# A change to a kernel

A Trainium2 kernel in raw Bass. Each change is traced through the code before it is run; then its result is given, and at the end why.

## The inputs

The reference program's inputs, by name, type and shape:

~~~text
x: float32 [8, 1024, 512]
ctx_512: float32 [8, 64, 256]
g_xattn: float32 [1]
g_ffn: float32 [1]
L0_xattn_Wq: float32 [512, 512]
L0_xattn_bq: float32 [512]
L0_xattn_Wk: float32 [256, 512]
L0_xattn_bk: float32 [512]
L0_xattn_Wv: float32 [256, 512]
L0_xattn_bv: float32 [512]
L0_xattn_Wo: float32 [512, 512]
L0_xattn_bo: float32 [512]
L0_ffn_ternary_weight: int32 [512, 512]
L0_ffn_bias: float32 [512]
L0_ffn_act_scale: float32 []
~~~

## The kernel

This version passes the check below. Parts that the changes do not touch are left out, as marked.

~~~python
from contextlib import ExitStack
import concourse.bass as bass
from concourse import mybir
P = 128
D = 512
HEADS = 16
DK = D // HEADS
B, L, KEYS, DI = 8, 1024, 64, 256
GT = 512
T = GT // P
G = B * L // GT
GPB = L // GT
C = D // P
HPC = P // DK
PAIRS = HEADS // 2
CI = DI // P
VW = 2 * DK + 2
WSCALE = 16.0
PSCALE_LN = 6 * 0.6931471805599453
SSCALE = WSCALE * WSCALE
SM_SCALE = float(DK) ** -0.5 / SSCALE
EPS = 1e-5
# ... lines 23 to 32 stand in the diff
I32 = mybir.dt.int32
ALU = mybir.AluOpType
# ... lines 35 to 37 left out
G0, G1 = G - 2, G - 1
B1 = G1 // GPB
def has(g):
    return not isinstance(g, int) or 0 <= g < G
def build(nc, x, ctx_in, g_x, g_f, wq, bq, wk, bk, wv, bv, wo, bo, wt, bias, act_scale, out):
    x_g = x.rearrange("b (g p t) d -> (b g) p t d", g=GPB, p=P)
    out_g = out.rearrange("b (g p t) d -> (b g) p t d", g=GPB, p=P)
    with ExitStack() as ctx:
        def sb(name, shape, dt):
            return ctx.enter_context(nc.sbuf_tensor(name, shape, dt))
        def sem(name):
            return ctx.enter_context(nc.semaphore(name))
        ps_score = ctx.enter_context(nc.psum_tensor("ps_score", [P, 2, 1024], F32))
        ps_proj = ctx.enter_context(nc.psum_tensor("ps_proj", [P, 2, 512], F32))
        ps_tr = ctx.enter_context(nc.psum_tensor("ps_tr", [P, 2, 512], F32))
        x_in = sb("x_in", [P, 2, T, D], F32)
        res = sb("res", [P, 2, T, D], F32)
# ... lines 55 to 66 stand in the diff
        rden = sb("rden", [P, T, HEADS], F32)
        att = sb("att", [P, T, D], F32)
        attT_hi = sb("attT_hi", [P, C, GT], F16)
        attT_lo = sb("attT_lo", [P, C, GT], F16)
        y = sb("y", [P, T, D], F32)
        yq = sb("yq", [P, T, D], BF16)
# ... lines 73 to 85 left out
        wq_hi = sb("wq_hi", [P, C, D], F16)
        wq_lo = sb("wq_lo", [P, C, D], F16)
        wo_hi = sb("wo_hi", [P, C, D], F16)
        wo_lo = sb("wo_lo", [P, C, D], F16)
# ... lines 90 to 102 stand in the diff
        bqk_c = sb("bqk_c", [P, 2, C], F32)
        bqk16 = sb("bqk16", [P, 2, C], F32)
        bv_c = sb("bv_c", [P, C], F32)
        bo_b = sb("bo_b", [P, D], F32)
        bias_b = sb("bias_b", [P, D], F32)
        sc_in = sb("sc_in", [P, 3], F32)
        gate = sb("gate", [P, 2], F32)
# ... lines 110 to 112 left out
        wk32 = pT_lo[:, 0:4, :].bitcast(F32).rearrange("p a b -> p (a b)").rearrange("p (k n) -> p k n", k=CI)
        wv32 = pT_lo[:, 4:8, :].bitcast(F32).rearrange("p a b -> p (a b)").rearrange("p (k n) -> p k n", k=CI)
        wt32 = pT_hi[:, :, :].bitcast(I32).rearrange("p a b -> p (a b)").rearrange("p (k n) -> p k n", k=C)
        ctx32 = p32[:, 0, :].rearrange("p (r n) -> p r n", r=C)
        bv_hi, bv_lo = (p32[:, 1, i:i + 256].bitcast(F16).rearrange("p (k n) -> p k n", k=C) for i in (0, 256))
        ctxT_hi = attT_hi[:, 0:CI, :]
        ctxT_lo = attT_hi[:, CI:C, :]
# ... lines 120 to 127 stand in the diff
        ctx_loaded, wk_loaded, wv_loaded, wq_loaded, wo_loaded, wt_loaded = (
# ... lines 129 to 143 stand in the diff
        kv_projected, kv_hi_ready, kv_split = (sem(n) for n in ("kv_projected", "kv_hi_ready", "kv_split"))
        wtb_ready, wt_transposed, wt_ready = (sem(n) for n in ("wtb_ready", "wt_transposed", "wt_ready"))
        biases_ready, bias_ready = sem("biases_ready"), sem("bias_ready")
        st1_done, mv1_done, ve1_done, rstd1_done, ln1_done = (
            sem(n) for n in ("st1_done", "mv1_done", "ve1_done", "rstd1_done", "ln1_done"))
# ... lines 149 to 158 stand in the diff
        att_transposed, attT_hi_ready, attT_ready = (
            sem(n) for n in ("att_transposed", "attT_hi_ready", "attT_ready"))
        res_biased, wo_done, x1_ready = sem("res_biased"), sem("wo_done"), sem("x1_ready")
        nmean2_done, sq2_done, ve2_done, rstd2_done, a2_done, ln2_done = (
            sem(n) for n in ("nmean2_done", "sq2_done", "ve2_done", "rstd2_done", "a2_done", "ln2_done"))
        y_ready, yq_ready = sem("y_ready"), sem("yq_ready")
        y_rounded, yqT_ready = sem("y_rounded"), [sem("yqT_ready0"), sem("yqT_ready1")]
# ... lines 166 to 172 stand in the diff
        @block.sync
        def _(sp):
            sp.sem_inc(x_loaded[0], 16)
# ... lines 176 to 179 left out
            sp.dma_start(wk32, wk.rearrange("(k p) n -> p k n", p=P)).then_inc(wk_loaded, 16)
# ... lines 181 to 185 left out
            for dst, src in ((bv_c[:, :], bv),
# ... lines 187 to 191 left out
                sp.dma_start(dst, src).then_inc(small_loaded, 16)
            for slot in range(2):
                sp.sem_inc(out_stored[slot], 16)
            def transpose_xn(g, slot, halves=(0, 1)):
                for n in halves:
                    sp.wait_ge(xn_split, T * g + 2 * n + 2)
                    sp.sem_inc(split_seen, 1)
                    tiles = slice(2 * n, 2 * n + 2)
                    sp.dma_start(xnT[:, slot, tiles, :, :, :].rearrange("p t h c n -> p (t h c) n"),
                                 xn_hilo[:, tiles, :, :].rearrange("p t h d -> p (t h d)"),
                                 transpose=True).then_inc(xnT_ready, 16)
            def transpose_yq(g, n):
                sp.wait_ge(yq_ready, 2 * g + n + 1)
                sp.sem_inc(split_seen, 1)
# ... lines 206 to 239 stand in the diff
                    sp.dma_start(x_in[:, 1 - slot, :, :], x_g[s + 3]).then_inc(x_loaded[1 - slot], 16)
# ... lines 241 to 260 stand in the diff
            sp.dma_start(wt32, wt.rearrange("(k p) n -> p k n", p=P)).then_inc(wt_loaded, 16)
# ... lines 262 to 295 stand in the diff
            sp.dma_start(res[:, 1, :, :], x_g[G1]).then_inc(res_loaded[1], 16)
            transpose_yq(G0, 0)
# ... lines 298 to 302 left out
            sp.dma_start(out_g[G0], res[:, 0, :, :]).then_inc(out_stored[0], 16)
            for n in range(2):
                sp.wait_ge(out_ready, T * G1 + 2 * n + 2)
                sp.dma_start(out_g[G1][:, 2 * n:2 * n + 2, :],
                             res[:, 1, 2 * n:2 * n + 2, :]).then_inc(out_stored[1], 16)
# ... lines 308 to 310 left out
        def _(pe):
            def split_mm(dst, pairs, k0, k1):
                for n, (lhsT, rhs) in enumerate(pairs):
                    last = pe.matmul(dst, lhsT, rhs, start=k0 and n == 0, stop=k1 and n == len(pairs) - 1)
                return last
            def project_q(g, s, slot, c, ks=range(C)):
                if ks[0] > 0:
                    pass
                elif c >= 2:
                    pe.wait_ge(qT_ready, C * g + c - 1)
                elif has(s - 1):
                    pe.wait_ge(x1_ready, T * (s - 1) + c + 3)
                elif has(g - 1):
                    pe.wait_ge(qT_ready, C * (g - 1) + c + 3)
                if c == 0 and ks[0] == 0:
                    pe.wait_ge(xnT_ready, 32 * (g + 1))
                cs = slice(c * P, (c + 1) * P)
                for k in ks:
                    high, low = (xnT[:, slot, :, i, k, :] for i in range(2))
                    last = split_mm(ps_proj[:, c % 2, :],
                                    ((wq_hi[:, k, cs], high), (wq_hi[:, k, cs], low), (wq_lo[:, k, cs], high)),
# ... lines 332 to 368 stand in the diff
                    pe.wait_ge(att_ready, T * s + t - 1)
                else:
                    pe.wait_ge(p_hi_ready, C * s + t + 3)
                if t == 0:
                    pe.wait_ge(p_ready, (C - 1) * (s + 1))
                    pe.wait_ge(p_last_ready, s + 1)
                    pe.wait_ge(vb_ready, 64 * (b + 1))
                ts = slice(t * P, (t + 1) * P)
                for p in range(PAIRS):
                    col = (p // 4) * 512 + (p % 4) * VW
                    dst = ps_score[:, t % 2, col:col + VW]
                    pe.matmul(dst, pT_hi[:, p, ts], vb_hi[bank][:, p, :], start=True, stop=False)
                    pe.matmul(dst, pT_hi[:, p, ts], vb_lo[bank][:, p, :], start=False, stop=False)
                    last = pe.matmul(dst, pT_lo[:, p, ts], vb_hi[bank][:, p, :], start=False, stop=True)
                last.then_inc(pv_done, 1)
            def transpose_att(s, t):
                if t >= 2:
                    pe.wait_ge(attT_ready, T * s + t - 1)
                else:
                    pe.wait_ge(maxT_ready, s + 1)
# ... lines 389 to 391 left out
                for c in range(C):
                    last = pe.transpose(ps_tr[:, t % 2, c * P:(c + 1) * P], att[:, t, c * P:(c + 1) * P], ident[:, :])
                last.then_inc(att_transposed, 1)
            def project_out(g, s, t):
# ... lines 396 to 398 left out
                ts = slice(t * P, (t + 1) * P)
                for k in range(C):
                    last = split_mm(ps_proj[:, t % 2, :],
                                    ((attT_hi[:, k, ts], wo_hi[:, k, :]), (attT_hi[:, k, ts], wo_lo[:, k, :]),
                                     (attT_lo[:, k, ts], wo_hi[:, k, :])), k == 0, k == C - 1)
                last.then_inc(wo_done, 1)
            def feed_forward(g, s, t):
                if t >= 2:
                    pe.wait_ge(out_ready, T * g + t - 1)
                elif has(s + 1):
                    pe.wait_ge(qT_ready, C * (s + 1) + t + 3)
# ... lines 410 to 412 left out
                for k in range(C):
                    last = pe.matmul(ps_proj[:, t % 2, :], yqT[:, t, k, :], wt_T[:, k, :],
                                     start=k == 0, stop=k == C - 1)
                last.then_inc(ffn_done, 1)
            def step(s, b, slot, bank):
                for t in range(T):
                    if has(s - 1):
# ... lines 420 to 430 stand in the diff
                    project_q(s + 1, s, 1 - slot, 0, range(0, C // 2))
                if has(s):
                    transpose_max(s)
# ... lines 434 to 441 stand in the diff
                    if has(s - 1):
                        feed_forward(s - 1, s, t)
                    if has(s):
                        apply_v(s, b, bank, t)
                    if has(s) and t >= 2:
                        transpose_att(s, t - 2)
            pe.wait_ge(masks_ready, 2)
            pe.wait_ge(ctx_loaded, 16)
            for k in range(CI):
                for r in range(C):
                    last = pe.transpose(ps_score[:, 0, k * 512 + r * P:k * 512 + (r + 1) * P],
                                        ctx32[:, r, k * P:(k + 1) * P], ident[:, :])
            last.then_inc(ctx_transposed, 1)
# ... lines 455 to 463 stand in the diff
                    pairs = (((wk_hi[:, k, cs], ctxT_hi[:, k, :]), (wk_hi[:, k, cs], ctxT_lo[:, k, :]),
                              (wk_lo[:, k, cs], ctxT_hi[:, k, :])) if n < C else
                             ((ctxT_hi[:, k, cs], wv_hi[:, k, :]), (ctxT_hi[:, k, cs], wv_lo[:, k, :]),
                              (ctxT_lo[:, k, cs], wv_hi[:, k, :])))
                    last = split_mm(kv_bank(n), pairs, k == 0, k == CI - 1)
                last.then_inc(kv_projected, 1)
            def transpose_wt(n):
                bank = ps_tr[:, n, :].bitcast(BF16)
                for k in (n, n + 2):
                    for o in range(C):
                        last = pe.transpose(bank[:, (k // 2) * D + o * P:(k // 2) * D + (o + 1) * P],
                                            wtb[:, o, k * P:(k + 1) * P], identb[:, :])
                last.then_inc(wt_transposed, 1)
            def project_bv():
                pe.wait_ge(bv_ready, 1)
                pe.wait_ge(wo_ready, C)
                for k in range(C):
                    last = split_mm(ps_tr[:, 1, :], ((bv_hi[:, k, :], wo_hi[:, k, :]), (bv_hi[:, k, :], wo_lo[:, k, :]),
                                                     (bv_lo[:, k, :], wo_hi[:, k, :])), k == 0, k == C - 1)
                last.then_inc(bv_projected, 1)
# ... lines 484 to 487 left out
                project_q(0, -1, 0, 0, range(k, k + 1))
            for c in range(1, C):
# ... lines 490 to 522 stand in the diff
            score_for_max(G1, B1, 1, 1)
# ... lines 524 to 526 left out
            score_for_max(G1, B1, 1, 2)
            score_for_max(G1, B1, 1, 3)
# ... lines 529 to 539 stand in the diff
                    transpose_att(G1, t - 2)
# ... lines 541 to 554 left out
        def _(act):
            def copy(dst, src, scale=1.0):
                return nc.scalar.activation(dst, src, ACT.Copy, scale=scale)
            def normalise(g, slot, t):
# ... lines 559 to 563 left out
                nc.scalar.activation(xn[:, t % 2, :], x_in[:, slot, t, :], ACT.Identity, scale=rstd1[:, slot, t:t + 1],
                                     bias=nb1[:, slot, t:t + 1]).then_inc(xn_ready, 1)
            def high_xn(g, t):
                if t == 0 and has(g - 1):
                    act.wait_ge(xnT_ready, 32 * g)
                act.wait_ge(xn_ready, T * g + t + 1)
# ... lines 570 to 581 stand in the diff
                    act.wait_ge(p_ready, (C - 1) * s + c - 1)
# ... lines 583 to 595 left out
            def scaled_norm2(g, slot, t):
# ... lines 597 to 599 left out
                elif t == 1 and has(g + 1):
                    act.wait_ge(maxT_ready, g + 2)
# ... lines 602 to 650 left out
            copy(ctxT_hi, ps_score[:, 0, :].rearrange("p (k n) -> p k n", k=CI)).then_inc(ctxT_hi_ready, 1)
# ... lines 652 to 656 left out
            for k in range(C):
                copy(wq_hi[:, k, :], wq32[:, k, :], WSCALE).then_inc(wq_hi_ready, 1)
# ... lines 659 to 662 left out
            copy(wv_hi, wv32, WSCALE).then_inc(wv_hi_ready, 1)
            for t in range(T):
                normalise(1, 1, t)
                high_xn(1, t)
                if t >= 1:
                    high_qT(0, t - 1)
            act.wait_ge(wo_loaded, 16)
# ... lines 670 to 697 stand in the diff
            high_attT(G0, 2)
# ... lines 699 to 723 left out
        def _(dve):
            V = nc.vector
            links = [0]
            def link(ins):
                links[0] += 1
                ins.then_inc(chain, 1)
                dve.wait_ge(chain, links[0])
            def variance(g):
                dve.wait_ge(st1_done, T * (g + 1))
                dve.sem_inc(stats_seen, 1)
                for t in range(T):
                    V.bn_aggr(mv1[:, t, :], st1[:, t, :]).then_inc(mv1_done, 1)
                dve.wait_ge(mv1_done, T * (g + 1))
                V.tensor_scalar(ve1[:, :], mv1[:, :, 1], EPS, None, ALU.add).then_inc(ve1_done, 1)
            def stats1(b1, slot, t):
                if t == 0:
                    dve.wait_ge(x_loaded[slot], 16 * b1)
                V.bn_stats(st1[:, t, :], x_in[:, slot, t, :]).then_inc(st1_done, 1)
            def low_p_last(s):
                dve.wait_ge(p_hi_ready, C * (s + 1))
                V.tensor_tensor(pT_lo[:, PAIRS - 2:PAIRS, :].rearrange("p a n -> p (a n)"), p32[:, (C - 1) % 2, :],
                                pT_hi[:, PAIRS - 2:PAIRS, :].rearrange("p a n -> p (a n)"),
                                ALU.subtract).then_inc(p_last_ready, 1)
            def shift1(g, slot):
                dve.wait_ge(rstd1_done, g + 1)
                for t in range(T):
                    V.tensor_scalar(nb1[:, slot, t:t + 1], mv1[:, t, 0:1], rstd1[:, slot, t:t + 1], -1.0,
# ... lines 751 to 761 stand in the diff
                dve.wait_ge(wo_done, T * g + t + 1)
                V.scalar_tensor_tensor(out=res[:, slot, t, :], in0=ps_proj[:, t % 2, :], scalar=consts[:, 0:1],
                                       in1=res[:, slot, t, :], op0=ALU.mult, op1=ALU.add,
                                       accum_out=sum2[:, t:t + 1]).then_inc(x1_ready, 1)
            def mean2(g, t):
                dve.wait_ge(x1_ready, T * g + t + 1)
                V.tensor_scalar(nmean2[:, t:t + 1], sum2[:, t:t + 1], -1.0 / D, None, ALU.mult).then_inc(nmean2_done, 1)
            def variance2(g, n):
# ... lines 770 to 779 stand in the diff
                                ALU.mult).then_inc(a2_done, 1)
                dve.wait_ge(a2_done, 2 * g + n + 1)
                for t in (2 * n, 2 * n + 1):
                    V.tensor_scalar(nb2[:, t:t + 1], nmean2[:, t:t + 1], a2[:, t:t + 1], None,
                                    ALU.mult).then_inc(ln2_done, 1)
            def round_y(g, t):
                dve.wait_ge(y_ready, T * g + t + 1)
                V.tensor_scalar(yq[:, t, :], ps_tr[:, 1 - t % 2, :], MAGIC, MAGIC, ALU.add,
                                ALU.subtract).then_inc(y_rounded, 1)
            def add_ffn(g, slot, t):
                dve.wait_ge(x1_biased, T * g + t + 1)
                dve.wait_ge(ffn_done, T * g + t + 1)
                V.scalar_tensor_tensor(out=res[:, slot, t, :], in0=ps_proj[:, t % 2, :], scalar=consts[:, 3:4],
                                       in1=res[:, slot, t, :], op0=ALU.mult, op1=ALU.add).then_inc(out_ready, 1)
            def divide(s, t):
# ... lines 795 to 798 left out
                V.reciprocal(den, heads[:, :, :, DK]).then_inc(rden_ready, 1)
                dve.wait_ge(rden_ready, T * s + t + 1)
                V.tensor_tensor(att[:, t, :].rearrange("p (n h d) -> p n h d", n=2, d=DK), heads[:, :, :, 0:DK],
                                den.unsqueeze(3).broadcast_to([P, 2, 8, DK]), ALU.mult).then_inc(att_ready, 1)
            def low_attT(s, t):
                dve.wait_ge(attT_hi_ready, T * s + t + 1)
                cols = slice(t * P, (t + 1) * P)
                V.tensor_tensor(attT_lo[:, :, cols], ps_tr[:, t % 2, :].rearrange("p (c n) -> p c n", c=C),
                                attT_hi[:, :, cols], ALU.subtract).then_inc(attT_ready, 1)
            def step(s, b, slot, bank):
# ... lines 809 to 816 left out
                row_max(s, 2)
# ... lines 818 to 820 left out
                row_max(s, 3)
# ... lines 822 to 829 stand in the diff
                low_qT(s + 1, 0)
                shift2(s - 1, 1)
                if has(s + 3):
                    for t in range(2):
                        stats1(b + (slot + 3) // 2 + 1, 1 - slot, t)
                low_qT(s + 1, 1)
# ... lines 836 to 851 left out
            def low_kv(n):
                dve.wait_ge(kv_hi_ready, n + 1)
                if n < C:
                    V.scalar_tensor_tensor(out=kT_lo[:, n, :], in0=kv_bank(n), scalar=bqk16[:, 1, n:n + 1],
                                           in1=kT_hi[:, n, :], op0=ALU.add, op1=ALU.subtract).then_inc(kv_split, 1)
# ... lines 857 to 862 stand in the diff
            for t in range(T):
                dve.wait_ge(x0_loaded[t // 2], 16)
# ... lines 865 to 870 stand in the diff
            dve.wait_ge(wk_hi_ready, 1)
# ... lines 872 to 893 stand in the diff
                low_weight(wo_lo[:, k, :], wo32[:, k, :], wo_hi[:, k, :]).then_inc(wo_ready, 1)
            low_qT(0, 3)
            for t in range(T):
                stats1(2, 0, t)
            variance(2)
# ... lines 899 to 920 stand in the diff
            V.tensor_scalar(bo_b[:, :], bo_b[:, :], gate[:, 0:1], None, ALU.mult).then_inc(biases_ready, 1)
            for t in range(T):
                stats1(2, 1, t)
            variance(3)
            low_qT(1, 2)
# ... lines 926 to 937 left out
            row_max(G1, 0)
            low_attT(G0, 2)
            row_max(G1, 1)
            low_attT(G0, 3)
            attention_of(G0, 0, 0)
# ... lines 943 to 950 stand in the diff
            round_y(G0, 0)
# ... lines 952 to 983 left out
        def _(pool):
            gp = nc.gpsimd
            def rsqrt1(g, slot):
                pool.wait_ge(ve1_done, g + 1)
                gp.tensor_tensor(rstd1[:, slot, :], ve1[:, :], half[:, :], ALU.pow).then_inc(rstd1_done, 1)
# ... lines 989 to 1013 left out
            def step(s, b, slot, bank):
# ... lines 1015 to 1027 left out
                if has(s + 3):
                    rsqrt1(s + 3, 1 - slot)
# ... lines 1030 to 1032 left out
                for t in range(T):
                    bias_x(s, b, slot, t)
# ... lines 1035 to 1067 stand in the diff
            for c in range(C - 1):
                low_p(0, c)
            rsqrt1(3, 1)
# ... lines 1071 to 1113 left out
~~~

## The check

Each version is built for the chip and then run in the instruction-level simulator with its race detector on. The run must end, and the outputs must be finite and agree with the reference within bounds. A version can fail by a data race, a semaphore race, a deadlock, NaN or inf, wrong values, a read of memory that it has not written, or a refusal by the build. The simulator fills memory that was never written with NaN and refuses most reads of bytes that still belong to an earlier tile.

## Change 1, to the kernel above

~~~diff
--- before.py
+++ after.py
@@ -23,10 +23,7 @@
 QB = 127.0
 MAGIC = 12582912.0
 FMAX = 3.0e38
-Q_MOVES = 16 * 12
-K_MOVES = 16 * 3 * HPC
-Q_HILO_MOVES = 16 * 8
-K_HI_MOVES = 16 * 2 * HPC
+HALF = P // 2
 F32 = mybir.dt.float32
 F16 = mybir.dt.float16
 BF16 = mybir.dt.bfloat16
@@ -55,12 +52,10 @@
         xn = sb("xn", [P, 2, D], F32)
         xn_hilo = sb("xn_hilo", [P, T, 2, D], F16)
         xnT = sb("xnT", [P, 2, T, 2, C, P], F16)
-        qT_hi = sb("qT_hi", [P, C, GT], F16)
-        qT_lo = sb("qT_lo", [P, C, GT], F16)
-        q_hilo = sb("q_hilo", [P, PAIRS, GT], F16)
-        q_max = sb("q_max", [P, PAIRS, GT], F16)
-        nmax = sb("nmax", [P, T, HEADS], BF16)
-        nmaxT = sb("nmaxT", [HEADS, GT], F16)
+        qT_hi = sb("qT_hi", [P, 2, C, GT], F16)
+        qT_lo = sb("qT_lo", [P, 2, C, GT], F16)
+        nmax = sb("nmax", [P, T, P], BF16)
+        nmaxT = sb("nmaxT", [P, GT], F16)
         p32 = sb("p32", [P, 2, 2 * GT], F32)
         pT_hi = sb("pT_hi", [P, PAIRS, GT], F16)
         pT_lo = sb("pT_lo", [P, PAIRS, GT], F16)
@@ -90,13 +85,15 @@
         wt_T = sb("wt_T", [P, C, D], BF16)
         kT_hi = sb("kT_hi", [P, C, B * KEYS], F16)
         kT_lo = sb("kT_lo", [P, C, B * KEYS], F16)
-        v_all = sb("v_all", [P, B, D], F16)
-        kb_hi2 = sb("kb_hi", [P, 2, PAIRS, P], F16)
-        kb_lo2 = sb("kb_lo", [P, 2, PAIRS, P], F16)
+        kd_hi = sb("kd_hi", [P, C, B, 2, KEYS], F16)
+        kd_lo = sb("kd_lo", [P, C, B, 2, KEYS], F16)
+        selector = sb("selector", [P, C, 2, KEYS], F16)
+        own_half = sb("own_half", [P, 2], F32)
+        v2_hi = sb("v2_hi", [P, B // 2, D], F16)
+        v2_lo = sb("v2_lo", [P, B // 2, D], F16)
         vb_hi2 = sb("vb_hi", [P, 2, PAIRS, VW], F16)
         vb_lo2 = sb("vb_lo", [P, 2, PAIRS, VW], F16)
-        kb_hi, kb_lo, vb_hi, vb_lo = ([block_[:, bank, :, :] for bank in range(2)]
-                                      for block_ in (kb_hi2, kb_lo2, vb_hi2, vb_lo2))
+        vb_hi, vb_lo = ([block_[:, bank, :, :] for bank in range(2)] for block_ in (vb_hi2, vb_lo2))
         ident = sb("ident", [P, P], F32)
         identb = sb("identb", [P, P], BF16)
         half = sb("half", [P, T], F32)
@@ -120,8 +117,6 @@
         wk_hi, wk_lo = attT_lo[:, 0:2, :], attT_lo[:, 2:4, :]
         wv_hi, wv_lo = yq[:, 0:2, :].bitcast(F16), yq[:, 2:4, :].bitcast(F16)
         wtb = yqT[:, :, :, :].rearrange("p t c n -> p t (c n)")
-        v2_hi, v2_lo = (res[:, 1, i:i + 2, :].bitcast(F16).rearrange("p a (m n) -> p (a m) n", m=2)
-                        for i in (0, 2))
         x_loaded = [sem("x_loaded0"), sem("x_loaded1")]
         res_loaded = [sem("res_loaded0"), sem("res_loaded1")]
         out_stored = [sem("out_stored0"), sem("out_stored1")]
@@ -129,15 +124,15 @@
             sem(n) for n in ("ctx_loaded", "wk_loaded", "wv_loaded", "wq_loaded", "wo_loaded", "wt_loaded"))
         x0_loaded = [sem("x0_loaded0"), sem("x0_loaded1")]
         bqk_loaded, small_loaded = sem("bqk_loaded"), sem("small_loaded")
-        kb_first, q_first = [sem("kb_first0"), sem("kb_first1")], [sem("q_first0"), sem("q_first1")]
         masks_zeroed, masks_ready, half_ready = sem("masks_zeroed"), sem("masks_ready"), sem("half_ready")
         zeroed, gates_ready, chain = sem("zeroed"), sem("gates_ready"), sem("chain")
+        own_half_ready, selector_zeroed = sem("own_half_ready"), sem("selector_zeroed")
         bqk16_ready, bv_ready, bv_projected = sem("bqk16_ready"), sem("bv_ready"), sem("bv_projected")
         wq_hi_ready, wq_ready, wo_hi_ready, wo_ready = (
             sem(n) for n in ("wq_hi_ready", "wq_ready", "wo_hi_ready", "wo_ready"))
         wk_hi_ready, wk_ready, wv_hi_ready, wv_ready = (
             sem(n) for n in ("wk_hi_ready", "wk_ready", "wv_hi_ready", "wv_ready"))
-        v_moved, split_seen = sem("v_moved"), sem("split_seen")
+        split_seen = sem("split_seen")
         stats_seen, rounded_seen = sem("stats_seen"), sem("rounded_seen")
         ctx_transposed, ctxT_hi_ready, ctxT_ready = (
             sem(n) for n in ("ctx_transposed", "ctxT_hi_ready", "ctxT_ready"))
@@ -149,10 +144,9 @@
         xn_ready, xn_hi_ready, xn_split, xnT_ready = (
             sem(n) for n in ("xn_ready", "xn_hi_ready", "xn_split", "xnT_ready"))
         q_projected, qT_hi_ready, qT_ready = (sem(n) for n in ("q_projected", "qT_hi_ready", "qT_ready"))
-        kb_ready, vb_ready = sem("kb_ready"), sem("vb_ready")
+        kd_hi_ready, kd_lo_ready, vb_ready = sem("kd_hi_ready"), sem("kd_lo_ready"), sem("vb_ready")
         max_scored, max_ready, max_transposed, maxT_ready = (
             sem(n) for n in ("max_scored", "max_ready", "max_transposed", "maxT_ready"))
-        q_placed, max_spread, queries_seen = sem("q_placed"), sem("max_spread"), sem("queries_seen")
         scored, p32_ready, p_hi_ready, p_ready, p_last_ready = (
             sem(n) for n in ("scored", "p32_ready", "p_hi_ready", "p_ready", "p_last_ready"))
         pv_done, rden_ready, att_ready = sem("pv_done"), sem("rden_ready"), sem("att_ready")
@@ -166,7 +160,7 @@
         x1_biased, ffn_done, out_ready = sem("x1_biased"), sem("ffn_done"), sem("out_ready")
         block = ctx.enter_context(nc.Block())
         def kv_bank(n):
-            return ps_score[:, 1 - n % C // 2, n % 2 * 512:(n % 2 + 1) * 512]
+            return ps_score[:, (1 - n // 2) if n < C else (n - C) // 2, n % 2 * 512:(n % 2 + 1) * 512]
         def run_steps(step):
             for s in range(1, LAST_STEP + 1):
                 step(s, s // 2, s % 2, s // 2 % 2)
@@ -206,34 +200,13 @@
                 tiles = slice(2 * n, 2 * n + 2)
                 sp.dma_start(yqT[:, tiles, :, :].rearrange("p t c n -> p (t c) n"),
                              yq[:, tiles, :].rearrange("p t d -> p (t d)"), transpose=True).then_inc(yqT_ready[n], 16)
-            def place_queries(s, n):
-                sp.wait_ge(qT_ready, C * (s + 1) + 2 * n + 2)
-                if has(s):
-                    sp.sem_inc(queries_seen, 1)
-                    sp.wait_ge(scored, C * s + 2 * n + 2)
-                for dst, row, src in QUERY_PARTS:
-                    move_queries(dst, row, src, n, q_placed)
-            QUERY_PARTS = ((q_hilo, 0, qT_hi), (q_hilo, 64, qT_lo), (q_max, 0, qT_hi))
-            def move_queries(dst, row, src, n, placed):
-                for j in range(2):
-                    sp.dma_start(dst[row:row + 64, 4 * n + j:4 * n + j + 3:2, :],
-                                 src[64 * j:64 * j + 64, 2 * n:2 * n + 2, :]).then_inc(placed, 16)
-            def key_parts(bank):
-                return (kb_hi[bank], 0, kT_hi), (kb_hi[bank], 64, kT_hi), (kb_lo[bank], 0, kT_lo)
-            def place_keys(b, bank):
-                for dst, row, src in key_parts(bank):
-                    move_keys(dst, row, src, b, kb_ready)
-            def move_keys(dst, row, src, b, placed):
-                for j in range(HPC):
-                    row_j = row + j % 2 * DK
-                    sp.dma_start(dst[row_j:row_j + DK, j // 2:PAIRS:2, j % 2 * KEYS:(j % 2 + 1) * KEYS],
-                                 src[j * DK:(j + 1) * DK, :, bass.ts(b, KEYS)]).then_inc(placed, 16)
             def place_values(b, bank):
-                for dst, row in ((vb_hi[bank], 0), (vb_lo[bank], KEYS)):
+                rows = slice(b % 2 * KEYS, (b % 2 + 1) * KEYS)
+                for dst, src in ((vb_hi[bank], v2_hi), (vb_lo[bank], v2_lo)):
                     for h in range(2):
                         sp.dma_start(dst[h * KEYS:(h + 1) * KEYS, :, h * (DK + 1):h * (DK + 1) + DK],
-                                     v_all[row:row + KEYS, bass.ts(b, 1), :]
-                                     .rearrange("p o (a e d) -> p (o a) e d", e=2, d=DK)[:, :, h, :]).then_inc(vb_ready, 16)
+                                     src[rows, b // 2, :].rearrange("p (a e d) -> p a e d", e=2, d=DK)[:, :, h, :]
+                                     ).then_inc(vb_ready, 16)
             def step(s, b, slot, bank):
                 if has(s - 1) and has(s + 3):
                     sp.wait_ge(xn_ready, T * (s + 2))
@@ -241,20 +214,14 @@
                 if has(s):
                     sp.wait_ge(out_stored[slot], 16 * (b + 1))
                     sp.dma_start(res[:, slot, :, :], x_g[s]).then_inc(res_loaded[slot], 16)
-                if slot == 1 and has(s + 1):
-                    sp.wait_ge(scored, C * s)
-                    place_keys(b + 1, 1 - bank)
                 if slot == 0 and has(s - 1):
                     sp.wait_ge(pv_done, T * (s - 1))
                     place_values(b, bank)
                 if has(s + 2):
                     transpose_xn(s + 2, slot)
-                for n in range(2):
-                    if has(s - 1):
+                if has(s - 1):
+                    for n in range(2):
                         transpose_yq(s - 1, n)
-                    if has(s + 1):
-                        place_queries(s, n)
-                if has(s - 1):
                     sp.wait_ge(out_ready, T * s)
                     sp.dma_start(out_g[s - 1], res[:, 1 - slot, :, :]).then_inc(out_stored[1 - slot], 16)
             transpose_xn(0, 0)
@@ -262,34 +229,13 @@
             sp.dma_start(wo32, wo.rearrange("(k p) n -> p k n", p=P)).then_inc(wo_loaded, 16)
             sp.wait_ge(xn_ready, T)
             sp.dma_start(x_in[:, 0, :, :], x_g[2]).then_inc(x_loaded[0], 16)
-            sp.wait_ge(zeroed, 6)
-            sp.wait_ge(masks_ready, 4)
-            sp.wait_ge(kv_split, C)
-            for part in key_parts(0)[0:2]:
-                move_keys(*part, 0, kb_first[0])
-            for n in range(2):
-                sp.wait_ge(qT_ready, 2 * n + 2)
-                for part in QUERY_PARTS[0:2]:
-                    move_queries(*part, n, q_first[0])
-                transpose_xn(1, 1, (n,))
+            transpose_xn(1, 1)
             sp.wait_ge(xn_ready, 2 * T)
             sp.dma_start(x_in[:, 1, :, :], x_g[3]).then_inc(x_loaded[1], 16)
-            move_keys(*key_parts(0)[2], 0, kb_first[1])
-            for n in range(2):
-                move_queries(*QUERY_PARTS[2], n, q_first[1])
+            sp.wait_ge(zeroed, 5)
+            sp.wait_ge(kv_split, C + 1)
+            place_values(0, 0)
             sp.wait_ge(kv_split, C + B // 2)
-            for half_n in range(2):
-                for row, src in ((0, v2_hi), (KEYS, v2_lo)):
-                    sp.dma_start(v_all[row:row + KEYS, half_n:B:2, :],
-                                 src[half_n * KEYS:(half_n + 1) * KEYS, :, :]).then_inc(v_moved, 16)
-            sp.wait_ge(kb_first[0], K_HI_MOVES)
-            sp.wait_ge(kb_first[1], K_MOVES - K_HI_MOVES)
-            sp.sem_inc(kb_ready, K_MOVES)
-            sp.wait_ge(q_first[0], Q_HILO_MOVES)
-            sp.wait_ge(q_first[1], Q_MOVES - Q_HILO_MOVES)
-            sp.sem_inc(q_placed, Q_MOVES)
-            sp.wait_ge(v_moved, 64)
-            place_values(0, 0)
             step(0, 0, 0, 0)
             run_steps(step)
             sp.wait_ge(out_stored[1], 16 * (B1 + 1))
@@ -332,37 +278,44 @@
                                     k == 0, k == C - 1)
                 if ks[-1] == C - 1:
                     last.then_inc(q_projected, 1)
-            def score_for_max(s, b, bank, t):
+            def score_for_max(s, b, slot, t):
                 if t >= 2:
                     pe.wait_ge(max_ready, T * s + t - 1)
                 elif has(s - 1):
                     pe.wait_ge(att_ready, T * (s - 1) + t + 3)
-                if t == 0 and has(s - 1):
-                    pe.wait_ge(q_placed, Q_MOVES * (s + 1))
-                    pe.wait_ge(kb_ready, K_MOVES * (b + 1))
-                for p in range(PAIRS):
-                    last = pe.matmul(ps_score[:, t % 2, p * P:(p + 1) * P], q_hilo[:, p, t * P:(t + 1) * P],
-                                     kb_hi[bank][:, p, :], start=True, stop=True)
+                if t == 0:
+                    pe.wait_ge(qT_hi_ready, C * (s + 1))
+                for c in range(C):
+                    for j in range(2):
+                        rows = slice(j * HALF, (j + 1) * HALF)
+                        last = pe.matmul(ps_score[:, t % 2, j * 512 + c * P:j * 512 + (c + 1) * P],
+                                         qT_hi[rows, slot, c, t * P:(t + 1) * P],
+                                         kd_hi[rows, c, b, :, :].rearrange("p e k -> p (e k)"), start=True, stop=True)
                 last.then_inc(max_scored, 1)
             def transpose_max(s):
                 if has(s - 1):
                     pe.wait_ge(attT_ready, T * (s - 1) + 3)
                 pe.wait_ge(max_ready, T * (s + 1))
                 for t in range(T):
-                    last = pe.transpose(ps_tr[:, 0, 0:2 * P].bitcast(BF16)[0:HEADS, t * P:(t + 1) * P],
+                    last = pe.transpose(ps_tr[:, 0, 0:2 * P].bitcast(BF16)[:, t * P:(t + 1) * P],
                                         nmax[:, t, :], identb[:, :])
                 last.then_inc(max_transposed, 1)
-            def score(s, bank, c):
+            def score(s, b, slot, c):
                 if c >= 2:
                     pe.wait_ge(p_hi_ready, C * s + c - 1)
                 else:
                     pe.wait_ge(max_ready, T * s + c + 3)
-                pe.wait_ge(max_spread, C * s + c + 1)
-                for j in range(2):
-                    p = 2 * c + j
-                    dst = ps_score[:, c % 2, j * GT:(j + 1) * GT]
-                    pe.matmul(dst, kb_hi[bank][:, p, :], q_hilo[:, p, :], start=True, stop=False)
-                    last = pe.matmul(dst, kb_lo[bank][:, p, :], q_max[:, p, :], start=False, stop=True)
+                pe.wait_ge(qT_ready, C * s + c + 1)
+                pe.wait_ge(maxT_ready, s + 1)
+                halves = [slice(j * HALF, (j + 1) * HALF) for j in range(2)]
+                keys = [kd[:, c, b, :, :].rearrange("p e k -> p (e k)") for kd in (kd_hi, kd_lo)]
+                terms = ((keys[0], qT_hi[:, slot, c, :]), (keys[0], qT_lo[:, slot, c, :]),
+                         (keys[1], qT_hi[:, slot, c, :]),
+                         (selector[:, c, :, :].rearrange("p e k -> p (e k)"), nmaxT[:, :]))
+                for n, (lhsT, rhs) in enumerate(terms):
+                    for j, rows in enumerate(halves):
+                        last = pe.matmul(ps_score[:, c % 2, j * GT:(j + 1) * GT], lhsT[rows, :], rhs[rows, :],
+                                         start=n == 0, stop=n == len(terms) - 1)
                 last.then_inc(scored, 1)
             def apply_v(s, b, bank, t):
                 if t >= 2:
@@ -420,11 +373,11 @@
                         project_out(s - 1, s, t)
                     if has(s):
                         if t == 0:
-                            score_for_max(s, b, bank, 0)
+                            score_for_max(s, b, slot, 0)
                     if t == 0 and has(s - 1):
                         transpose_att(s - 1, 2)
                     if t < T - 1 and has(s):
-                        score_for_max(s, b, bank, t + 1)
+                        score_for_max(s, b, slot, t + 1)
                     if t == 0 and has(s - 1):
                         transpose_att(s - 1, 3)
                 if has(s + 1):
@@ -434,8 +387,8 @@
                 if has(s + 1):
                     project_q(s + 1, s, 1 - slot, 0, range(C // 2, C))
                 for n in range(2):
-                    score(s, bank, 2 * n)
-                    score(s, bank, 2 * n + 1)
+                    score(s, b, slot, 2 * n)
+                    score(s, b, slot, 2 * n + 1)
                     project_q(s + 1, s, 1 - slot, n + 1)
                 project_q(s + 1, s, 1 - slot, C - 1)
                 for t in range(T):
@@ -455,9 +408,8 @@
             pe.wait_ge(ctxT_ready, 1)
             pe.wait_ge(wk_ready, 1)
             def project_kv(n):
-                if n >= C:
-                    pe.wait_ge(kv_split, n - C + 1)
                 if n == C:
+                    pe.wait_ge(kv_split, C)
                     pe.wait_ge(wv_ready, 1)
                 cs = slice(n % C * P, (n % C + 1) * P)
                 for k in range(CI):
@@ -490,33 +442,33 @@
                 project_q(0, -1, 0, c)
             for n in range(B // 2):
                 project_kv(C + n)
-            pe.wait_ge(wtb_ready, 1)
-            transpose_wt(0)
-            transpose_wt(1)
-            pe.wait_ge(kv_split, C + B // 2)
-            pe.wait_ge(kb_first[0], K_HI_MOVES)
-            pe.wait_ge(q_first[0], Q_HILO_MOVES)
+            pe.wait_ge(kd_hi_ready, 2)
+            pe.wait_ge(kv_split, C + 2)
             score_for_max(0, 0, 0, 0)
+            pe.wait_ge(kv_split, C + 4)
             score_for_max(0, 0, 0, 1)
             project_q(1, 0, 1, 0)
             score_for_max(0, 0, 0, 2)
             score_for_max(0, 0, 0, 3)
             project_q(1, 0, 1, 1)
-            pe.wait_ge(wt_ready, 2)
             transpose_max(0)
             project_bv()
-            pe.wait_ge(q_first[1], Q_MOVES - Q_HILO_MOVES)
-            pe.wait_ge(kb_first[1], K_MOVES - K_HI_MOVES)
-            score(0, 0, 0)
-            score(0, 0, 1)
+            pe.wait_ge(kd_lo_ready, 2)
+            pe.wait_ge(masks_ready, 4)
+            score(0, 0, 0, 0)
+            score(0, 0, 0, 1)
             project_q(1, 0, 1, 2)
-            score(0, 0, 2)
-            score(0, 0, 3)
+            score(0, 0, 0, 2)
+            score(0, 0, 0, 3)
             project_q(1, 0, 1, 3)
             pe.wait_ge(biases_ready, 1)
+            pe.wait_ge(wtb_ready, 1)
+            transpose_wt(0)
+            transpose_wt(1)
             for t in range(T):
                 apply_v(0, 0, 0, t)
                 if t >= 2:
+                    pe.wait_ge(wt_ready, t - 1)
                     transpose_att(0, t - 2)
             run_steps(step)
             score_for_max(G1, B1, 1, 0)
@@ -529,11 +481,11 @@
             project_out(G0, G1, 1)
             transpose_max(G1)
             project_out(G0, G1, 2)
-            score(G1, 1, 0)
-            score(G1, 1, 1)
+            score(G1, B1, 1, 0)
+            score(G1, B1, 1, 1)
             project_out(G0, G1, 3)
-            score(G1, 1, 2)
-            score(G1, 1, 3)
+            score(G1, B1, 1, 2)
+            score(G1, B1, 1, 3)
             for t in range(T):
                 apply_v(G1, B1, 1, t)
                 if t >= 2:
@@ -570,12 +522,11 @@
                 copy(xn_hilo[:, t, 0, :], xn[:, t % 2, :]).then_inc(xn_hi_ready, 1)
             def high_qT(g, c):
                 act.wait_ge(q_projected, C * g + c + 1)
-                nc.scalar.activation(qT_hi[:, c, :], ps_proj[:, c % 2, :], ACT.Identity,
+                nc.scalar.activation(qT_hi[:, g % 2, c, :], ps_proj[:, c % 2, :], ACT.Identity,
                                      bias=bqk16[:, 0, c:c + 1]).then_inc(qT_hi_ready, 1)
             def max_rows(s):
                 act.wait_ge(max_transposed, s + 1)
-                copy(nmaxT[0:HEADS, :], ps_tr[:, 0, 0:2 * P].bitcast(BF16)[0:HEADS, :],
-                     1.0 / SSCALE).then_inc(maxT_ready, 1)
+                copy(nmaxT[:, :], ps_tr[:, 0, 0:2 * P].bitcast(BF16), 1.0 / SSCALE).then_inc(maxT_ready, 1)
             def probabilities(s, c):
                 act.wait_ge(scored, C * s + c + 1)
                 if c >= 2:
@@ -670,28 +621,28 @@
             for k in range(C):
                 copy(wo_hi[:, k, :], wo32[:, k, :], WSCALE).then_inc(wo_hi_ready, 1)
             high_qT(0, C - 1)
+            act.wait_ge(small_loaded, 16 * 6)
+            nc.scalar.activation(gate[:, :], sc_in[:, 0:2], ACT.Tanh).then_inc(gates_ready, 1)
             for n in range(C, C + B // 2):
                 high_kv(n)
-            act.wait_ge(small_loaded, 16 * 6)
-            nc.scalar.activation(gate[:, :], sc_in[:, 0:2], ACT.Tanh).then_inc(gates_ready, 1)
-            for n in range(2):
-                act.wait_ge(wt_transposed, n + 1)
-                copy(wt_T[:, n:C:2, :], ps_tr[:, n, :].bitcast(BF16).rearrange("p (m d) -> p m d", m=2)
-                     ).then_inc(wt_ready, 1)
             for t in range(T):
                 normalise(2, 0, t)
                 high_xn(2, t)
-            act.wait_ge(q_first[0], Q_HILO_MOVES)
-            act.wait_ge(q_first[1], Q_MOVES - Q_HILO_MOVES)
-            high_qT(1, 0)
+                if t == 1:
+                    high_qT(1, 0)
+            high_qT(1, 1)
             max_rows(0)
-            high_qT(1, 1)
+            act.wait_ge(wtb_ready, 1)
             probabilities(0, 0)
             probabilities(0, 1)
             high_qT(1, 2)
             probabilities(0, 2)
             probabilities(0, 3)
             high_qT(1, 3)
+            for n in range(2):
+                act.wait_ge(wt_transposed, n + 1)
+                copy(wt_T[:, n:C:2, :], ps_tr[:, n, :].bitcast(BF16).rearrange("p (m d) -> p m d", m=2)
+                     ).then_inc(wt_ready, 1)
             high_attT(0, 0)
             high_attT(0, 1)
             run_steps(step)
@@ -751,11 +702,12 @@
                                     ALU.mult, ALU.mult).then_inc(ln1_done, 1)
             def low_qT(g, c):
                 dve.wait_ge(qT_hi_ready, C * g + c + 1)
-                V.scalar_tensor_tensor(out=qT_lo[:, c, :], in0=ps_proj[:, c % 2, :], scalar=bqk16[:, 0, c:c + 1],
-                                       in1=qT_hi[:, c, :], op0=ALU.add, op1=ALU.subtract).then_inc(qT_ready, 1)
+                V.scalar_tensor_tensor(out=qT_lo[:, g % 2, c, :], in0=ps_proj[:, c % 2, :],
+                                       scalar=bqk16[:, 0, c:c + 1], in1=qT_hi[:, g % 2, c, :], op0=ALU.add, op1=ALU.subtract).then_inc(qT_ready, 1)
             def row_max(s, t):
                 dve.wait_ge(max_scored, T * s + t + 1)
-                V.tensor_reduce(nmax[:, t, :], ps_score[:, t % 2, :].rearrange("p (h k) -> p h k", k=KEYS),
+                V.tensor_reduce(nmax[:, t, :].rearrange("p (j h) -> p j h", j=2)[:, :, 0:HEADS // 2],
+                                ps_score[:, t % 2, :].rearrange("p (j h k) -> p j h k", j=2, k=KEYS),
                                 AX_X, ALU.max, negate=True).then_inc(max_ready, 1)
             def add_attention(g, slot, t):
                 dve.wait_ge(res_biased, T * g + t + 1)
@@ -770,10 +722,6 @@
                 dve.wait_ge(sq2_done, T * g + 2 * n + 2)
                 V.tensor_scalar(ve2[:, 2 * n:2 * n + 2], sq2[:, 2 * n:2 * n + 2], 1.0 / D, EPS,
                                 ALU.mult, ALU.add).then_inc(ve2_done, 1)
-            def spread_max(s, c):
-                dve.wait_ge(maxT_ready, s + 1)
-                V.tensor_copy(q_max[64:64 + HEADS, 2 * c:2 * c + 2, :],
-                              nmaxT[:, :].unsqueeze(1).broadcast_to([HEADS, 2, GT])).then_inc(max_spread, 1)
             def shift2(g, n):
                 dve.wait_ge(rstd2_done, 2 * g + n + 1)
                 V.tensor_scalar(a2[:, 2 * n:2 * n + 2], rstd2[:, 2 * n:2 * n + 2], consts[:, 2:3], None,
@@ -822,8 +770,6 @@
                 shift2(s - 1, 0)
                 add_attention(s - 1, 1 - slot, 3)
                 mean2(s - 1, 3)
-                for c in range(C):
-                    spread_max(s, c)
                 variance2(s - 1, 1)
                 round_y(s - 1, 0)
                 round_y(s - 1, 1)
@@ -857,6 +803,10 @@
                 else:
                     V.tensor_tensor(v2_lo[:, n - C, :], kv_bank(n), v2_hi[:, n - C, :],
                                     ALU.subtract).then_inc(kv_split, 1)
+            def own_block(dst, src, ready):
+                for e in range(2):
+                    V.tensor_scalar(dst[:, :, :, e, :], src[:, :, :].rearrange("p c (b k) -> p c b k", k=KEYS),
+                                    own_half[:, e:e + 1], None, ALU.mult).then_inc(ready, 1)
             def low_weight(dst, src32, src_hi):
                 return V.scalar_tensor_tensor(out=dst, in0=src32, scalar=WSCALE, in1=src_hi,
                                               op0=ALU.mult, op1=ALU.subtract)
@@ -865,6 +815,8 @@
                 stats1(1, 0, t)
             variance(0)
             shift1(0, 0)
+            dve.wait_ge(wk_loaded, 16)
+            V.tensor_scalar(wk_hi, wk32, WSCALE, None, ALU.mult).then_inc(wk_hi_ready, 1)
             dve.wait_ge(ctxT_hi_ready, 1)
             V.tensor_tensor(ctxT_lo, ps_score[:, 0, :].rearrange("p (k n) -> p k n", k=CI), ctxT_hi,
                             ALU.subtract).then_inc(ctxT_ready, 1)
@@ -872,22 +824,27 @@
             low_weight(wk_lo, wk32, wk_hi).then_inc(wk_ready, 1)
             dve.wait_ge(bqk_loaded, 32)
             V.tensor_scalar(bqk16[:, :, :], bqk_c[:, :, :], WSCALE, None, ALU.mult).then_inc(bqk16_ready, 1)
+            for t in range(T):
+                stats1(1, 1, t)
+            variance(1)
             for k in range(C):
                 dve.wait_ge(wq_hi_ready, k + 1)
                 low_weight(wq_lo[:, k, :], wq32[:, k, :], wq_hi[:, k, :]).then_inc(wq_ready, 1)
-            for t in range(T):
-                stats1(1, 1, t)
-            variance(1)
-            low_kv(0)
             shift1(1, 1)
-            for n in range(1, C):
+            for n in range(C):
                 low_kv(n)
-            low_qT(0, 0)
             dve.wait_ge(wv_hi_ready, 1)
             low_weight(wv_lo, wv32, wv_hi).then_inc(wv_ready, 1)
-            dve.wait_ge(wt_loaded, 16)
-            V.tensor_scalar(wtb, wt32, -1.0, None, ALU.add).then_inc(wtb_ready, 1)
+            dve.wait_ge(own_half_ready, 5)
+            own_block(kd_hi, kT_hi, kd_hi_ready)
+            low_qT(0, 0)
+            dve.wait_ge(kv_split, C)
+            own_block(kd_lo, kT_lo, kd_lo_ready)
             low_qT(0, 1)
+            dve.wait_ge(small_loaded, 16 * 6)
+            link(V.tensor_copy(bv_hi, bv_c[:, :].unsqueeze(2).broadcast_to([P, C, P])))
+            V.tensor_tensor(bv_lo, bv_c[:, :].unsqueeze(2).broadcast_to([P, C, P]), bv_hi,
+                            ALU.subtract).then_inc(bv_ready, 1)
             low_qT(0, 2)
             for k in range(C):
                 dve.wait_ge(wo_hi_ready, k + 1)
@@ -899,22 +856,18 @@
             for n in range(C, C + B // 2):
                 low_kv(n)
             shift1(2, 0)
-            dve.wait_ge(small_loaded, 16 * 6)
-            link(V.tensor_copy(bv_hi, bv_c[:, :].unsqueeze(2).broadcast_to([P, C, P])))
-            V.tensor_tensor(bv_lo, bv_c[:, :].unsqueeze(2).broadcast_to([P, C, P]), bv_hi,
-                            ALU.subtract).then_inc(bv_ready, 1)
+            row_max(0, 0)
+            row_max(0, 1)
+            low_qT(1, 0)
+            row_max(0, 2)
+            row_max(0, 3)
+            low_qT(1, 1)
             dve.wait_ge(gates_ready, 1)
             link(V.tensor_scalar(consts[:, 0:1], gate[:, 0:1], 1.0 / SSCALE, None, ALU.mult))
             link(V.tensor_scalar(consts[:, 1:2], sc_in[:, 2:3], 1e-5, FMAX, ALU.max, ALU.min))
             link(V.reciprocal(consts[:, 2:3], consts[:, 1:2]))
             link(V.tensor_scalar(consts[:, 3:4], gate[:, 1:2], consts[:, 1:2], None, ALU.mult))
             V.tensor_scalar(bias_b[:, :], bias_b[:, :], gate[:, 1:2], None, ALU.mult).then_inc(bias_ready, 1)
-            for t in range(T):
-                row_max(0, t)
-            for c in range(C):
-                spread_max(0, c)
-            low_qT(1, 0)
-            low_qT(1, 1)
             dve.wait_ge(bv_projected, 1)
             link(V.scalar_tensor_tensor(out=bo_b[:, :], in0=ps_tr[:, 1, :], scalar=1.0 / WSCALE, in1=bo_b[:, :],
                                         op0=ALU.mult, op1=ALU.add))
@@ -943,8 +896,6 @@
             row_max(G1, 2)
             row_max(G1, 3)
             attention_of(G0, 0, 1)
-            for c in range(C):
-                spread_max(G1, c)
             variance2(G0, 0)
             attention_of(G0, 0, 2)
             shift2(G0, 0)
@@ -1035,33 +986,37 @@
             gp.memset(half[:, :], -0.5).then_inc(half_ready, 1)
             gp.memset(ident[:, :], 0.0).then_inc(masks_zeroed, 1)
             gp.memset(identb[:, :], 0.0).then_inc(masks_zeroed, 1)
-            gp.memset(kb_lo2[:, :, :, :].rearrange("p b a n -> p (b a n)").bitcast(F32), 0.0).then_inc(masks_zeroed, 1)
-            pool.wait_ge(masks_zeroed, 3)
+            gp.memset(selector[:, :, :, :].rearrange("p c e k -> p (c e k)").bitcast(F32), 0.0).then_inc(selector_zeroed, 1)
+            gp.memset(own_half[:, :], 0.0).then_inc(own_half_ready, 1)
+            pool.wait_ge(masks_zeroed, 2)
             for eye in (ident, identb):
                 gp.affine_select(out=eye[:, :], in_=eye[:, :], compare_op=ALU.not_equal, fill=1.0, base=0,
                                  pattern=[[-1, P]], channel_multiplier=1).then_inc(masks_ready, 1)
-            gp.memset(kb_hi2[:, :, :, :].rearrange("p b a n -> p (b a n)").bitcast(F32), 0.0).then_inc(zeroed, 1)
+            gp.memset(nmax[:, :, :].rearrange("p t n -> p (t n)").bitcast(F32), 0.0).then_inc(zeroed, 1)
             for block_ in (vb_lo2, vb_hi2):
                 gp.memset(block_[:, :, :, :].rearrange("p b a n -> p (b a n)").bitcast(F32), 0.0).then_inc(zeroed, 1)
             pool.wait_ge(zeroed, 3)
             gp.memset(vb_hi2[0:KEYS, :, :, DK:DK + 1], 1.0).then_inc(zeroed, 1)
             gp.memset(vb_hi2[KEYS:P, :, :, 2 * DK + 1:VW], 1.0).then_inc(zeroed, 1)
             pool.wait_ge(zeroed, 5)
+            for j in range(HPC):
+                pool.wait_ge(own_half_ready, j + 1)
+                gp.memset(own_half[j * DK:(j + 1) * DK, j % 2:j % 2 + 1], 1.0).then_inc(own_half_ready, 1)
+            pool.wait_ge(own_half_ready, HPC + 1)
             pool.wait_ge(half_ready, 1)
             rsqrt1(0, 0)
-            pool.wait_ge(wk_loaded, 16)
-            gp.tensor_scalar(wk_hi, wk32, WSCALE, None, ALU.mult).then_inc(wk_hi_ready, 1)
             for t in range(T):
                 low_xn(0, t)
-            for bank in range(2):
-                selector = kb_lo[bank].rearrange("p a (h k) -> p a h k", h=2)
-                gp.affine_select(out=selector, in_=selector, compare_op=ALU.not_equal, fill=SSCALE, base=-64,
-                                 pattern=[[-2, PAIRS], [-1, 2], [0, KEYS]],
+            rsqrt1(1, 1)
+            pool.wait_ge(selector_zeroed, 1)
+            for j in range(2):
+                gp.affine_select(out=selector[:, :, :, :], in_=selector[:, :, :, :], compare_op=ALU.not_equal,
+                                 fill=SSCALE, base=-j * HALF, pattern=[[-2, C], [-1, 2], [0, KEYS]],
                                  channel_multiplier=1).then_inc(masks_ready, 1)
-            gp.memset(q_max[:, :, :].rearrange("p a n -> p (a n)").bitcast(F32), 0.0).then_inc(zeroed, 1)
-            rsqrt1(1, 1)
             for t in range(T):
                 low_xn(1, t)
+            pool.wait_ge(wt_loaded, 16)
+            gp.tensor_scalar(wtb, wt32, -1.0, None, ALU.add).then_inc(wtb_ready, 1)
             rsqrt1(2, 0)
             for t in range(T):
                 low_xn(2, t)
~~~

### Trace

1. The diff in order.
 - Constants: `*_MOVES` go; `HALF = 64` comes.
 - Buffers: `qT_hi/lo` gain a slot dimension. `nmax` becomes [P,T,P] and `nmaxT` [P,GT]. `q_hilo`, `q_max`, `v_all`, `kb_*` go. `kd_hi/lo`, `selector`, `own_half`, and own storage for `v2_hi/lo` come.
 - Semaphores: `kb_first`, `q_first`, `v_moved`, `kb_ready`, `q_placed`, `max_spread`, `queries_seen` go; `own_half_ready`, `selector_zeroed`, `kd_hi_ready`, `kd_lo_ready` come.
 - `kv_bank`: n=4,5 move to slot 0, n=6,7 to slot 1.
 - SP: query and key moves go; `place_values` reads `v2_*`.
 - PE: scores run as 64-row halves; `transpose_wt` moves later.
 - ACT: slot index, full `max_rows`, new order.
 - DVE: `wk_hi`, `own_block`, new `row_max` layout, no `spread_max`.
 - Pool: `nmax`, `selector` and `own_half` setup, `wtb`.

2. Space per partition. Removed: 8+8+8+4+4 = 32 KiB. Added: 8 (qT), 16 (kd), 1 (selector), 8 (v2), 896 bytes (nmax) and 8 bytes. Growth is under 2 KiB, and the total cannot be formed because buffer lines are left out.

3. Head mapping. `own_half[j*DK:(j+1)*DK, j % 2:j % 2 + 1]` makes partition group j own column e=j%2. Row half j of chunk c therefore gives head 4c+2j+e at score columns j*512+c*128+e*64+k. `row_max` splits (j h k) with h=2c+e and writes `nmax` column 64j+2c+e. After the transpose that is row 64j+2c+e of `nmaxT`. The selector value `p - 64j - 2c - e` is zero on exactly that row. Pair p=2c+j matches `apply_v`, and `v2` rows b%2*64 at index b//2 match the old moves. Values agree.

4. Row tiles and PSUM: do the two row halves write one bank? `j*512` and `j*GT` fp32 are separate 2 KiB banks. The Trainium skill's PSUM page forbids different row tiles on one bank at the same time; here j=0 and j=1 always differ in bank. In `score`, each bank has one open group, started at n=0 and stopped at n=3. Closed.

5. KV banks. n=4 waits `kv_split` >= C, so all four banks have been read. `score_for_max(0,0,0,0)` uses slot 0 after C+2 (n=4,5), and t=1 uses slot 1 after C+4. Closed.

6. `nmax` zeroing by Pool against `row_max` by DVE. Pool passes `wait_ge(zeroed, 5)` before the four `own_half` memsets of ones; DVE waits `own_half_ready` 5 (1+4) before `own_block`. Ordered. All 128 columns are zeros or maxima, so `nmaxT` has no unwritten row.

7. `qT` slot reuse. `high_qT(s+1,c)` overwrites the slot that `score(s-1)` read. It waits `q_projected` C*(s+1)+c+1, from a PE matmul issued after `score(s-1)`; the skill's TensorE page gives matmuls program-order completion. Closed.

8. Did removing `place_queries` drop protection of `xnT`? `transpose_xn(s+2, slot)` overwrites the data of `project_q(s)`. For s>=2, SP has waited `out_ready` T*(s-1) in the preceding step, and that feed-forward follows `project_q(s)` on PE. For s=0, `xn_split` 10 depends on `high_xn(2,1)`, after ACT's `high_qT(0, C - 1)`. For s=1, the printed ACT prologue normalises nothing of group 3 before `high_qT(1, 3)`. Closed.

9. Aliases. `wt32` is `pT_hi`: ACT waits `wtb_ready` before `probabilities(0, 0)`. `bv_hi/lo` are `p32[:, 1]`: `probabilities(0, 1)` follows `scored` 2, after `project_bv` on PE. `transpose_wt(1)` writes `ps_tr` bank 1 after `biases_ready`, which follows DVE's read of that bank; bank 0 follows `maxT_ready`. The attention transposes wait `wt_ready` 1, then 2.

10. Startup cycle? DVE needs `wv_hi_ready` before `low_qT(0, 0)`; ACT gives it before `normalise(1, 1, t)`, which needs `shift1(1, 1)`, issued earlier on DVE. `shift1(1, 1)` needs Pool's `rsqrt1(1, 1)`, whose `ve1_done` 2 comes from `variance(1)`, earlier still. PE's `project_q` c=2 needs `qT_ready` 1; ACT reaches `high_qT(0, 0)` after that normalise. `low_qT(1, 1)` waits for ACT's `high_qT(1, 1)`, after `high_xn(2, 3)`, which needs `shift1(2, 0)`, before `row_max(0, 0)` on DVE. No cycle shows. ACT lines 659–662 are left out, so the place of the first `high_kv` calls is not seen.

11. Values. `place_values(0, 0)` waits `zeroed` 5 (1+2+2) and `kv_split` C+1, so `v2` index 0 is complete. Later batches follow C+4. Four DMAs of 16 give `vb_ready` 64 per batch. Closed.

12. Pool's new neighbours. The `own_half` loop waits `own_half_ready` j+1 before each memset, so each follows all earlier ones. The selector code is:
 `pool.wait_ge(selector_zeroed, 1)`
 `for j in range(2):`
 `gp.affine_select(out=selector[:, :, :, :], in_=selector[:, :, :, :], ...).then_inc(masks_ready, 1)`.
 Trip j=0 reads and writes all of `selector`. Trip j=1 reads and writes the same bytes straight after. Is there a wait between? The only one stands before the loop. `masks_ready` would be 3 after trip 0, yet nothing on Pool waits for 3.

13. Does Pool's queue order close it? The removed loop took `kb_lo[bank]`, a different block per trip, so its two selects never overlapped. The GPSIMD page says completion does not hold back the next Pool instruction; its explicit stale-read case concerns partitions of different cores, and here each core revisits its own partitions. That weakens the silicon hazard but is not a completion wait. The kernel's own Pool code waits even for a same-engine overwrite: `pool.wait_ge(zeroed, 3)` stands between the memset of `vb_hi2` and the memsets of its ones. The eye selects likewise wait on `masks_zeroed`. The second select therefore has an unordered read-after-write and write-after-write on 1 KiB per partition.

14. Consumers: PE waits `masks_ready` 4, so both selects finish before `score`; that does not order them with each other. The loop runs once, early, on every schedule.

15. Weighing. Mapping, banks, aliases and startup waits close; the one open place is the pair of in-place selects on `selector`. It would be met long before any output. The forecast is a data race there; the remaining doubt is whether the detector accepts Pool program order over identical partitions.

Verdict before the run: it fails with a data race (chance of passing: 27 in 100).

### Result

The version failed with a data race.

~~~text
RaceCondition: Single-core race (core 0)
READ(selector) without proper synchronization with prior op WRITE(selector) which is Pool instruction #28, but this READ is only synchronized with Pool instructions through #24.
Prior Instruction I-9189 :  PL TensorScalarAffineSelect out=[dt.float16@selector_set:[[512, 128], [1, 512]]] in=[R[Pool_val_1132462080_9190], dt.float16@selector_set:[[512, 128], [1, 512]]] base=0 pattern=[[-2, 4], [-1, 2], [0, 64]] channel_multiplier=1 compare_op=AluOpType.not_equal fill_value=nan  update:S[masks_ready]++1
Current Instruction I-9192 :  PL TensorScalarAffineSelect out=[dt.float16@selector_set:[[512, 128], [1, 512]]] in=[R[Pool_val_1132462080_9193], dt.float16@selector_set:[[512, 128], [1, 512]]] base=-64 pattern=[[-2, 4], [-1, 2], [0, 64]] channel_multiplier=1 compare_op=AluOpType.not_equal fill_value=nan  update:S[masks_ready]++1
~~~

## Trying a fix

Step 12 found it. Current instruction I-9192 (base=-64, trip j=1) reads `selector`, which prior instruction I-9189 (base=0, trip j=0, Pool #28) writes; the read is synchronized only through #24. Trip j needs `masks_ready` at j + 2: two eye selects plus j selector selects.

~~~diff
--- before.py
+++ after.py
@@ -1011,4 +1011,5 @@
             pool.wait_ge(selector_zeroed, 1)
             for j in range(2):
+                pool.wait_ge(masks_ready, j + 2)
                 gp.affine_select(out=selector[:, :, :, :], in_=selector[:, :, :, :], compare_op=ALU.not_equal,
                                  fill=SSCALE, base=-j * HALF, pattern=[[-2, C], [-1, 2], [0, KEYS]],
~~~

The wait for 2 counts the eye selects and precedes trip 0; the wait for 3 also counts trip 0, so trip 1 reads and overwrites a finished `selector`. Both counts come from earlier Pool instructions, so no cycle arises, and PE's final count stays 4. The `own_half` loop already waits for each predecessor. The remaining doubt is a second fault hidden by this early stop, in the reordered startup or in the left-out lines. Chance of passing: 72 in 100.

The patched version passed the check.

The run confirms that the wait between the two selects is enough for the check; the patched version was not run on a chip. It cures the ordering. "Trip j needs `masks_ready` at j + 2" is too broad: trip 0 touches neither eye mask, so its wait for 2 is surplus order. A wait for 3 before the second trip alone would be another place to mend.

## Why change 1 failed

The deciding rule comes from the message: a Pool read needs synchronization with the prior Pool write, and queue order does not count. Before the change each trip took its own `kb_lo[bank]`, so no select read another's output.

On a chip, both operands start at partition 0 and cover the same 128 partitions, so each Q7 core rereads only what it wrote. The Trainium skill's GPSIMD page has a core start the next instruction when it finishes its share, and puts the stale read at partitions a different core wrote. By that page only the checker objects; not run.

The trace in hindsight. The forecast was right. Steps 12 and 13 decided it, and both hold. Step 10 rests partly on left-out ACT lines, as it says. Step 15's doubt, whether the checker accepts Pool program order over identical partitions, is settled: it does not. The trace named no second fault, and the patched version's pass agrees with the mapping, bank, alias and startup steps in the simulator.

To carry over. When a loop on the Pool queue changes from separate buffers to one buffer updated in place, check for a completion wait between its trips: a wait before the loop covers only the first, and this checker does not take queue order instead.
